# A change to a kernel

A Trainium2 kernel in raw Bass. Each change is traced through the code before it is run; then its result is given, and at the end why.

## The inputs

From the reference program:

~~~python
kernel_name = 'mk_xattn_ffn_d1_seqx_r8_77ffc2'
~~~

The reference program's inputs, by name, type and shape:

~~~text
x: float32 [64, 64, 128]
ctx_1024: float32 [64, 64, 128]
L0_xattn_igate_kernel: float32 [384, 4]
L0_xattn_igate_bias: float32 [4]
L0_xattn_fgate_kernel: float32 [384, 4]
L0_xattn_fgate_bias: float32 [4]
L0_xattn_outnorm_scale: float32 [128]
L0_ffn_Wqkv: float32 [6, 128, 3072]
L0_ffn_q_scale: float32 [6, 64]
L0_ffn_k_scale: float32 [6, 64]
L0_ffn_Wo: float32 [6, 1024, 128]
L0_ffn_ln_g: float32 [6, 128]
L0_ffn_ln_b: float32 [6, 128]
L0_ffn_W1: float32 [6, 128, 682]
L0_ffn_b1: float32 [6, 682]
L0_ffn_W2: float32 [6, 341, 128]
L0_ffn_b2: float32 [6, 128]
~~~

## The kernel

This version passes the check below. Parts that the changes do not touch are left out, as marked.

~~~python
from contextlib import ExitStack
import numpy as np
import concourse.bass as bass
from concourse import mybir
F32 = mybir.dt.float32
F32R = mybir.dt.float32r
BF16 = mybir.dt.bfloat16
I32 = mybir.dt.int32
ALU = mybir.AluOpType
ACT = mybir.ActivationFunctionType
AX_X = mybir.AxisListType.X
NSEQ, S, D = 64, 64, 128
NPAIR = NSEQ // 2
TOK = 2 * S
NTOK = NSEQ * S
NTILE = NPAIR
NQUAD = NTILE // 2
DEPTH, HEADS, DH = 6, 16, 64
INNER = HEADS * DH
XH = 4
XD = D // XH
FF = 341
FCH = [128, 128, FF - 256]
WINDOW = 32
NVEC = 9
MASKED = -1.0e30
MAGIC = float(0x5F3759DF)
WCOL = [0, INNER, 512, INNER + 512, 2 * INNER, 2 * INNER + 512]
UNITS = 8
GSTEPS, SSTEPS, MSTEPS = 12, 14, 32
SCANS = UNITS * GSTEPS
MIXING = SCANS + SSTEPS
def constants():
    half = np.arange(0, DH, 2, dtype=np.float64)
# ... lines 35 to 42 left out
    rot = np.tile(rot, (2, 1, 1)).astype(np.float32).reshape(TOK, 4 * DH)
    i, j = np.arange(S)[:, None], np.arange(S)[None]
    band = np.where((j <= i) & (j >= i - WINDOW), 0.0, MASKED).astype(np.float32)
    band = np.tile(band, (2, 8))
    causal = np.tile(np.where(i <= j, 0.0, MASKED).astype(np.float32), (2, 1))
    return rot, band, causal
def transformer_program(nc, x, ctx_in, wgate, bgate, outnorm, wqkv, qscale, kscale, wo, w1, w2, vec,
                        rot_c, band_c, causal_c, out):
    with ExitStack() as stack:
        def sb(name, shape, dt=F32):
            return stack.enter_context(nc.sbuf_tensor(name, shape, dt))
        def bank(name):
            return stack.enter_context(nc.psum_tensor(name, [128, 512], F32))
        def sem(name):
            return stack.enter_context(nc.semaphore(name))
        QKV = [bank("qkv0"), bank("qkv1")]
        TP = [bank("tp0"), bank("tp1")]
        SC = [bank("sc0"), bank("sc1")]
        OT = [bank("ot0"), bank("ot1")]
        SCX = [SC[0], SC[1], QKV[0], QKV[1]]
# ... lines 63 to 73 left out
        vecs_all = sb("vecs_all", [128, DEPTH * NVEC])
        vecs = sb("vecs", [128, NVEC])
# ... lines 76 to 86 left out
        xs_hi = sb("xs_hi", [128, 256], F32R)
        xs_lo = sb("xs_lo", [128, 256], F32R)
# ... lines 89 to 139 left out
        qkv_mm, t_mm, s_mm, pt_mm, pv_mm, wo_mm = map(sem, ("qkv_mm", "t_mm", "s_mm", "pt_mm", "pv_mm", "wo_mm"))
        mean_mm, var_mm, w1_mm, w2_mm = map(sem, ("mean_mm", "var_mm", "w1_mm", "w2_mm"))
        qk_sq, qkv_evac, qkt_evac, e_exp, pt_evac, ot_evac = map(
            sem, ("qk_sq", "qkv_evac", "qkt_evac", "e_exp", "pt_evac", "ot_evac"))
        fsq_done, fln_done, frs_done, gelu_done, whi_done = map(
            sem, ("fsq_done", "fln_done", "frs_done", "gelu_done", "whi_done"))
        ss_red, newton, qn_ready, u_ready, s_max, s_sub, e_sum, e_inv = map(
            sem, ("ss_red", "newton", "qn_ready", "u_ready", "s_max", "s_sub", "e_sum", "e_inv"))
        resid, xs_half, xs_ready, fx_ready, fc_ready, fn_step, fxn_ready, h_ready, ffn_done = map(
            sem, ("resid", "xs_half", "xs_ready", "fx_ready", "fc_ready", "fn_step", "fxn_ready", "h_ready", "ffn_done"))
        wlo_done, tabs_ready, vec_ready = sem("wlo_done"), sem("tabs_ready"), sem("vec_ready")
        t_done, rot_ready, pn_ready = sem("t_done"), sem("rot_ready"), sem("pn_ready")
        end_mm, end_add = sem("end_mm"), sem("end_add")
        ST = [psm[:, k, :] for k in range(12)]
        HALVES = (slice(0, 64), slice(64, 128))
# ... lines 155 to 158 left out
        def g3(ap, n):
            return ap.rearrange("p (a n) -> p a n", n=n)
# ... lines 161 to 200 left out
        def _(pool):
# ... lines 202 to 208 left out
            gps.affine_select(out=ident[:], in_=ident[:], compare_op=ALU.not_equal, fill=1.0, base=0,
                              pattern=[[-1, 128]], channel_multiplier=1).then_inc(const_made, 1)
            def rotate(n, i, first=False):
                tab = tabs[:, (i % 2) * 2 * DH:(i % 2) * 2 * DH + DH]
                pool.wait_ge(qn_ready, 4 * n + i + 1)
                if not first:
                    pool.wait_ge(t_mm, 4 * n + i - 3)
                gps.tensor_tensor(g3(tr[:, i, :], DH), g3(qn[:, i, :], DH), mid(tab, 8), ALU.mult).then_inc(t_done, 1)
                pool.wait_ge(t_done, 4 * n + i + 1)
                pool.wait_ge(u_ready, 4 * n + i + 1)
                gps.tensor_tensor(tr[:, i, :], tr[:, i, :], ur[:, i, :], ALU.add).then_inc(rot_ready, 1)
            def normalise(m, g):
                pool.wait_ge(e_inv, 2 * m + g + 1)
                gps.tensor_tensor(g3(es[:, g, :], S), g3(es[:, g, :], S), bc(sinv[:, g, :], S),
                                  ALU.mult).then_inc(pn_ready, 1)
            def step(n, a=True, b=True, first=False):
                if b:
                    normalise(n - 1, 0)
                if a:
                    rotate(n, 0, first)
                if b:
                    normalise(n - 1, 1)
                if a:
                    for i in range(1, 4):
                        rotate(n, i, first)
            step(0, b=False, first=True)
            step(1)
            with pool.Fori(0, DEPTH - 1) as L:
                with pool.Fori(1, NQUAD) as q:
                    n = NTILE * L + 2 * q
# ... lines 239 to 249 left out
        def _(pe):
# ... lines 251 to 303 left out
            def project(n, par, i, first=False, layer=None):
                if layer is not None:
                    pe.wait_ge(whi_done, 6 * layer + i + 1)
                    pe.wait_ge(wlo_done, 6 * layer + i + 1)
                if not first or i >= 2:
                    pe.wait_ge(qkv_evac, 6 * n + i - 1)
                bk = QKV[i % 2]
                xh, xl = (t[:, par * 128:(par + 1) * 128] for t in (xs_hi, xs_lo))
                wh, wl = (t[:, WCOL[i]:WCOL[i] + 512] for t in (w_hi, w_lo))
                mm(bk[:], xh, wh, start=True, stop=False)
                mm(bk[:], xh, wl, start=False, stop=False)
                mm(bk[:], xl, wh, start=False, stop=True).then_inc(qkv_mm, 1)
            def transposes(m, i, first):
                if not first and i == 0:
                    pe.wait_ge(pt_evac, 2 * m)
                if i >= 2:
                    pe.wait_ge(qkt_evac, 4 * m + i - 1)
                pe.wait_ge(rot_ready, 4 * m + i + 1)
                for k in range(4):
                    last = nc.tensor.transpose(TP[i % 2][:, k * 128:(k + 1) * 128], tr[:, i, k * 128:(k + 1) * 128], ident[:])
                last.then_inc(t_mm, 1)
            def scores(m, g, first, ffn_before=None):
                if not first:
                    pe.wait_ge(s_sub, 2 * m + g - 1)
                if ffn_before is not None:
                    pe.wait_ge(ffn_done, ffn_before)
                pe.wait_ge(qkt_evac, 4 * m + 2 * g + 2)
                mm(SC[g][:], identb[:], band[:], start=True, stop=True)
                for k in range(4):
                    for s in range(2):
                        for h in range(2):
                            sl, c = HALVES[h], k * 128 + s * 64
                            last = mm(SC[g][sl, c:c + 64], qT[sl, g, k, s * 64:s * 64 + 64],
                                      kT[sl, g, k, s * 64:s * 64 + 64], start=False, stop=True,
                                      skip_group_check=True)
                last.then_inc(s_mm, 1)
            def prob_transposes(m, g, ffn=None):
                if g == 1 and ffn is not None:
                    pe.wait_ge(h_ready, 3 * ffn + 2)
                pe.wait_ge(pn_ready, 2 * m + g + 1)
                for k in range(4):
                    last = nc.tensor.transpose(TP[1 - g][:, k * 128:(k + 1) * 128], es[:, g, k * 128:(k + 1) * 128], ident[:])
                last.then_inc(pt_mm, 1)
            def values(m, g, par, first, ffn=None):
                if g == 0:
                    if not first:
                        pe.wait_ge(resid, m)
                    if ffn is not None:
                        pe.wait_ge(h_ready, 3 * ffn + 3)
                    pe.wait_ge(qkv_evac, 6 * m + 6)
                pe.wait_ge(pt_evac, 2 * m + g + 1)
                if g == 0:
                    carry_wait()
                else:
                    carry_wait(256)
                for k in range(4):
                    for h in range(2):
                        for s in range(2):
                            hd = 8 * g + 2 * k + h
                            last = mm(OT[s][HALVES[h], (4 * g + k) * 64:(4 * g + k) * 64 + 64],
                                      vt[HALVES[s], par, hd * DH:(hd + 1) * DH],
                                      pT[HALVES[s], g, k, h * 64:h * 64 + 64], start=True, stop=True)
                last.then_inc(pv_mm, 1)
            def out_product(w, L):
                pe.wait_ge(ld_wo, 16 * L + 16)
                pe.wait_ge(ot_evac, w + 1)
                for k in range(8):
                    last = mm(OT[0][:, 0:128], wo_s[:, k, :], oT[:, k, :], start=(k == 0), stop=(k == 7))
                last.then_inc(wo_mm, 1)
            def ffn_mean(f):
                pe.wait_ge(fx_ready, f + 1)
                mm(OT[1][:, 0:256], ones[:], fx[:], start=True, stop=True).then_inc(mean_mm, 1)
            def ffn_var(f):
                pe.wait_ge(fsq_done, f + 1)
                mm(OT[1][:, 256:512], ones[:], fsq[:], start=True, stop=True).then_inc(var_mm, 1)
            def ffn_up(f, L):
                pe.wait_ge(ld_ffn, 32 * L + 32)
                pe.wait_ge(fxn_ready, f + 1)
                for bk, parts in ((OT[0], ((1, 0), (1, 1))), (OT[1], ((1, 2), (0, 2))), (TP[0], ((0, 0), (0, 1)))):
                    for k, (gate, c) in enumerate(parts):
                        o = gate * FF + c * 128
                        last = mm(bk[0:FCH[c], k * 256:(k + 1) * 256], w1_s[:, o:o + FCH[c]], fxn[:], start=True, stop=True)
                    last.then_inc(w1_mm, 1)
            def ffn_down(f, m):
                pe.wait_ge(s_sub, 2 * m + 1)
                pe.wait_ge(h_ready, 3 * f + 3)
                for c in range(3):
                    last = mm(SC[0][:, 0:256], w2_s[0:FCH[c], c, :], fh[0:FCH[c], c, :], start=(c == 0), stop=(c == 2))
                last.then_inc(w2_mm, 1)
            def step(n, par, L, a=True, b=True, w=True, f=None, first=False, b_first=False, ffn_before=None, quad=None,
                     layer=None):
                m = n - 1
                if a:
                    if quad is not None:
                        pe.wait_ge(xs_ready, quad + 1)
                    project(n, par, 0, first, layer)
                if w:
                    out_product(n - 2, L)
                if b:
                    transposes(m, 0, b_first)
                    transposes(m, 1, b_first)
                if a:
                    project(n, par, 1, first, layer)
                if b:
                    scores(m, 0, b_first, ffn_before)
                if f is not None:
                    ffn_mean(f)
                if a:
                    project(n, par, 2, first, layer)
                if b:
                    transposes(m, 2, b_first)
                    transposes(m, 3, b_first)
                if a:
                    project(n, par, 3, first, layer)
                if b:
                    scores(m, 1, b_first)
                if f is not None:
                    ffn_var(f)
                if a:
                    project(n, par, 4, first, layer)
                if b:
                    prob_transposes(m, 0)
                if f is not None:
                    ffn_up(f, L)
                if a:
                    project(n, par, 5, first, layer)
                if b:
                    values(m, 0, 1 - par, b_first, f)
                    prob_transposes(m, 1, f)
                    values(m, 1, 1 - par, b_first)
                if f is not None:
                    ffn_down(f, m)
            pe.wait_ge(const_made, 6)
            step(0, 0, 0, b=False, w=False, first=True, quad=0, layer=0)
            step(1, 1, 0, w=False, b_first=True)
            with pe.Fori(0, DEPTH - 1) as L:
                with pe.Fori(1, NQUAD) as q:
                    n, g = NTILE * L + 2 * q, NQUAD * L + q
                    step(n, 0, L, ffn_before=g - 1, quad=g)
                    step(n + 1, 1, L, f=g - 1)
                n, g = NTILE * L + NTILE, NQUAD * L + NQUAD
                step(n, 0, L, ffn_before=g - 1, quad=g, layer=L + 1)
                step(n + 1, 1, L, f=g - 1)
            with pe.Fori(1, NQUAD) as q:
                n, g = NTILE * (DEPTH - 1) + 2 * q, NQUAD * (DEPTH - 1) + q
                step(n, 0, DEPTH - 1, ffn_before=g - 1, quad=g)
                step(n + 1, 1, DEPTH - 1, f=g - 1)
            n, g = DEPTH * NTILE, DEPTH * NQUAD
            step(n, 0, DEPTH - 1, a=False, ffn_before=g - 1)
            out_product(n - 1, DEPTH - 1)
            ffn_mean(g - 1)
            ffn_var(g - 1)
            ffn_up(g - 1, DEPTH - 1)
            ffn_down(g - 1, n - 1)
            for k in range(UNITS):
                pe.wait_ge(ffn_done, g)
                if k >= 2:
                    pe.wait_ge(end_add, k - 1)
# ... lines 462 to 466 left out
        def _(act):
            fn = nc.scalar.activation
            EPS = cst[:, 0:1]
            ONE = cst[:, 1:2]
            act.wait_ge(const_made, 6)
            act.wait_ge(ld_ctx, 32)
            def ln_act(base, meanwhile=None):
                act.wait_ge(chain, base + 3)
                fn(psq[:], st_x[:], ACT.Square).then_inc(chain, 1)
                if meanwhile is not None:
# ... lines 477 to 517 left out
            def split_hi(L, first=False):
                act.wait_ge(ld_wqkv, 16 * L + 16)
                for i in range(6):
                    if not first:
                        act.wait_ge(qkv_mm, 6 * NTILE * L - 5 + i)
                    sl = slice(WCOL[i], WCOL[i] + 512)
                    nc.scalar.copy(w_hi[:, sl], w_raw[:, sl]).then_inc(whi_done, 1)
            def evacuate_qk(n, i, first):
                act.wait_ge(qkv_mm, 6 * n + i + 1)
                if not first or i >= 2:
                    act.wait_ge(ss_red, 4 * n + i - 1)
                fn(sq[:, i % 2, :], QKV[i % 2][:], ACT.Square).then_inc(qk_sq, 1)
                if not first:
                    act.wait_ge(qn_ready, 4 * n + i - 3)
                nc.scalar.copy(raw[:, i, :], QKV[i % 2][:]).then_inc(qkv_evac, 1)
            def evacuate_v(n, i, par, early):
                act.wait_ge(qkv_mm, 6 * n + i + 1)
                if not early and i == 4:
                    act.wait_ge(pv_mm, 2 * n - 2)
                nc.scalar.copy(vt[:, par, (i - 4) * 512:(i - 3) * 512], QKV[i % 2][:]).then_inc(qkv_evac, 1)
            def evacuate_t(m, i, first):
                act.wait_ge(t_mm, 4 * m + i + 1)
                if not first:
                    act.wait_ge(s_mm, 2 * m - 1 + i // 2)
                dst = (qT, kT)[i % 2]
                nc.scalar.copy(dst[:, i // 2, :, :].rearrange("p k n -> p (k n)"), TP[i % 2][:]).then_inc(qkt_evac, 1)
            def exponent(m, g):
                act.wait_ge(s_sub, 2 * m + g + 1)
                fn(es[:, g, :], es[:, g, :], ACT.Exp).then_inc(e_exp, 1)
            def evacuate_pt(m, g, first):
                act.wait_ge(pt_mm, 2 * m + g + 1)
                if not first:
                    act.wait_ge(pv_mm, 2 * m - 1 + g)
                nc.scalar.copy(pT[:, g, :, :].rearrange("p k n -> p (k n)"), TP[1 - g][:]).then_inc(pt_evac, 1)
            def evacuate_ot(m, first):
                act.wait_ge(pv_mm, 2 * m + 2)
                if not first:
                    act.wait_ge(wo_mm, m)
                for s in range(2):
                    last = nc.scalar.copy(oT[:, :, s * 64:s * 64 + 64], g3(OT[s][:], 64))
                last.then_inc(ot_evac, 1)
            def ffn_square(f):
                act.wait_ge(fc_ready, f + 1)
                fn(fsq[:], fc[:], ACT.Square).then_inc(fsq_done, 1)
            def ffn_rstd(f):
                act.wait_ge(var_mm, f + 1)
                fn(fln[:], OT[1][:, 256:512], ACT.Ln, bias=EPS).then_inc(fln_done, 1)
                act.wait_ge(fln_done, f + 1)
                act.wait_ge(fn_step, f)
                fn(frs[:], fln[:], ACT.Exp, scale=-0.5).then_inc(frs_done, 1)
            def ffn_gelu(f, L):
                act.wait_ge(vec_ready, L + 1)
                act.wait_ge(w2_mm, f)
                for c in range(3):
                    if c != 1:
                        act.wait_ge(w1_mm, 3 * f + 1 + c // 2)
                    src = OT[0][:, c * 256:(c + 1) * 256] if c < 2 else OT[1][0:FCH[2], 0:256]
                    fn(fh[0:FCH[c], c, :], src, ACT.Gelu, bias=vecs[0:FCH[c], 6 + c:7 + c]).then_inc(gelu_done, 1)
            def step(n, par, L, a=True, b=True, f=None, first=False, b_first=False, early=False):
                m = n - 1
                if a:
                    evacuate_qk(n, 0, first)
                if b:
                    evacuate_t(m, 0, b_first)
                    evacuate_t(m, 1, b_first)
                if a:
                    evacuate_qk(n, 1, first)
                if f is not None:
                    ffn_square(f)
                if a:
                    evacuate_qk(n, 2, first)
                if b:
                    evacuate_t(m, 2, b_first)
                    evacuate_t(m, 3, b_first)
                if b:
                    exponent(m, 0)
                if a:
                    evacuate_qk(n, 3, first)
                if f is not None:
                    ffn_rstd(f)
                if a:
                    evacuate_v(n, 4, par, early)
                if b:
                    exponent(m, 1)
                    evacuate_pt(m, 0, b_first)
                if f is not None:
                    ffn_gelu(f, L)
                if a:
                    evacuate_v(n, 5, par, early)
                if b:
                    evacuate_pt(m, 1, b_first)
                    evacuate_ot(m, b_first)
            act.wait_ge(small_ready, 1)
            split_hi(0, first=True)
            step(0, 0, 0, b=False, first=True, early=True)
            step(1, 1, 0, b_first=True, early=True)
            with act.Fori(0, DEPTH - 1) as L:
                with act.Fori(1, NQUAD) as q:
                    n, g = NTILE * L + 2 * q, NQUAD * L + q
                    step(n, 0, L)
                    step(n + 1, 1, L, f=g - 1)
                n, g = NTILE * L + NTILE, NQUAD * L + NQUAD
                split_hi(L + 1)
                step(n, 0, L)
                step(n + 1, 1, L, f=g - 1)
            with act.Fori(1, NQUAD) as q:
                n, g = NTILE * (DEPTH - 1) + 2 * q, NQUAD * (DEPTH - 1) + q
                step(n, 0, DEPTH - 1)
                step(n + 1, 1, DEPTH - 1, f=g - 1)
            n, g = DEPTH * NTILE, DEPTH * NQUAD
            step(n, 0, DEPTH - 1, a=False)
            ffn_square(g - 1)
            ffn_rstd(g - 1)
            ffn_gelu(g - 1, DEPTH - 1)
        @block.vector
        def _(dve):
            v = nc.vector
# ... lines 635 to 687 left out
            with dve.Fori(0, UNITS) as u:
# ... lines 689 to 727 left out
                dve.wait_ge(chain, base + 19)
                tt(g3(hmix[:], XD), g3(hmix[:], XD), bc(ST[5], XD), ALU.mult).then_inc(chain, 1)
                dve.wait_ge(chain, base + 20)
                tt(g3(hmix[:], D), g3(hmix[:], D), mid(onorm[:], 4), ALU.mult).then_inc(chain, 1)
                x1 = xtok[:, bass.ds(u * 512, 512)]
                dve.wait_ge(chain, base + 21)
                tt(x1, x1, hmix[:], ALU.add).then_inc(chain, 1)
                ln_dve(base + 22, x1)
            def split_lo(L, first=False):
                for i in range(6):
                    dve.wait_ge(whi_done, 6 * L + i + 1)
                    sl = slice(WCOL[i], WCOL[i] + 512)
                    tt(w_lo[:, sl], w_raw[:, sl], w_hi[:, sl].bitcast(F32), ALU.subtract).then_inc(wlo_done, 1)
            def quad_views(q):
                cols = bass.ds(q * 256, 256) if not isinstance(q, int) else slice(q * 256, q * 256 + 256)
                return xT[0:64, cols], g3(xT[64:128, cols], S)[:, :, 0:S - 1]
            def late(t):
                return g3(t[64:128, :], S)[:, :, 1:S]
            def stationary(q, count, last_tile=None):
                if last_tile is not None:
                    dve.wait_ge(qkv_mm, 6 * last_tile + 6)
                lo, hi = quad_views(q)
                ts(xs_hi[0:64, :], lo, 1.0, None, ALU.mult)
                ts(late(xs_hi), hi, 1.0, None, ALU.mult).then_inc(xs_half, 1)
                dve.wait_ge(xs_half, count + 1)
                tt(xs_lo[0:64, :], lo, xs_hi[0:64, :].bitcast(F32), ALU.subtract)
                tt(late(xs_lo), hi, late(xs_hi[:].bitcast(F32)), ALU.subtract).then_inc(xs_ready, 1)
            def sum_squares(n, i, first):
                dve.wait_ge(qk_sq, 4 * n + i + 1)
                if i == 0 and not first:
                    dve.wait_ge(newton, 12 * n)
                v.tensor_reduce(ss[:, 8 * i:8 * i + 8], g3(sq[:, i % 2, :], DH), AX_X, ALU.add).then_inc(ss_red, 1)
            def norms(n, first):
                y, a, b = nwt[:, 0, :], nwt[:, 1, :], nwt[:, 2, :]
                dve.wait_ge(ss_red, 4 * n + 4)
                ts(ss[:], ss[:], 1e-24, None, ALU.max).then_inc(newton, 1)
                dve.wait_ge(newton, 12 * n + 1)
                ts(seed[:], ss[:].bitcast(I32), 1, None, ALU.logical_shift_right).then_inc(newton, 1)
                dve.wait_ge(newton, 12 * n + 2)
                if not first:
# ... lines 768 to 777 left out
            def scale_qk(n, i, first):
                dve.wait_ge(newton, 12 * n + 12)
                dve.wait_ge(qkv_evac, 6 * n + i + 1)
                if not first:
                    dve.wait_ge(t_done, 4 * n + i - 3)
                tt(g3(qn[:, i, :], DH), g3(raw[:, i, :], DH), bc(rinv[:, 8 * i:8 * i + 8], DH), ALU.mult).then_inc(qn_ready, 1)
                dve.wait_ge(qn_ready, 4 * n + i + 1)
                if not first:
                    dve.wait_ge(rot_ready, 4 * n + i - 3)
                o = (2 * (i % 2) + 1) * DH
                swapped = qn[:, i, :].rearrange("p (h t d) -> p h t d", t=2, d=32)[:, :, ::-1, :]
                tab = tabs[:, o:o + DH].rearrange("p (t d) -> p t d", t=2).unsqueeze(1).broadcast_to([128, 8, 2, 32])
                tt(ur[:, i, :].rearrange("p (h t d) -> p h t d", t=2, d=32), swapped, tab, ALU.mult).then_inc(u_ready, 1)
            def softmax_shift(m, g, first):
                dve.wait_ge(s_mm, 2 * m + g + 1)
                v.tensor_reduce(smax[:, g, :], g3(SC[g][:], S), AX_X, ALU.max).then_inc(s_max, 1)
                dve.wait_ge(s_max, 2 * m + g + 1)
                if not first:
                    dve.wait_ge(pt_mm, 2 * m + g - 1)
                tt(g3(es[:, g, :], S), g3(SC[g][:], S), bc(smax[:, g, :], S), ALU.subtract).then_inc(s_sub, 1)
            def softmax_sum(m, g, first):
                dve.wait_ge(e_exp, 2 * m + g + 1)
                v.tensor_reduce(ssum[:, g, :], g3(es[:, g, :], S), AX_X, ALU.add).then_inc(e_sum, 1)
                dve.wait_ge(e_sum, 2 * m + g + 1)
                if not first:
                    dve.wait_ge(pn_ready, 2 * m + g - 1)
                v.reciprocal(sinv[:, g, :], ssum[:, g, :]).then_inc(e_inv, 1)
            def residual(w, local):
                dve.wait_ge(wo_mm, w + 1)
                cols = bass.ds(local * 128, 128) if not isinstance(local, int) else slice(local * 128, local * 128 + 128)
                tt(xT[:, cols], OT[0][:, 0:128], xT[:, cols], ALU.add).then_inc(resid, 1)
            def ffn_input(f, q):
                dve.wait_ge(resid, 2 * f + 2)
                dve.wait_ge(fc_ready, f)
                lo, hi = quad_views(q)
                ts(fx[0:64, :], lo, 1.0, None, ALU.mult)
                ts(late(fx), hi, 1.0, None, ALU.mult).then_inc(fx_ready, 1)
            def ffn_centre(f):
                dve.wait_ge(mean_mm, f + 1)
                dve.wait_ge(fn_step, f)
                tt(fc[:], OT[1][:, 0:256], fx[:], ALU.subtract).then_inc(fc_ready, 1)
            def ffn_norm(f, L):
                dve.wait_ge(frs_done, f + 1)
                dve.wait_ge(w1_mm, 3 * f)
                stt(fxn[:], fc[:], -1.0, frs[:], ALU.mult, ALU.mult).then_inc(fn_step, 1)
                dve.wait_ge(fn_step, f + 1)
                ts(fxn[:], fxn[:], vecs[:, 0:1], vecs[:, 1:2], ALU.mult, ALU.add).then_inc(fxn_ready, 1)
            def ffn_hidden(f):
                for c in (0, 1, 2):
                    dve.wait_ge(gelu_done, 3 * f + c + 1)
                    if c == 0:
                        dve.wait_ge(w1_mm, 3 * f + 3)
                    rows = slice(0, FCH[c])
                    src = TP[0][rows, c * 256:(c + 1) * 256] if c < 2 else OT[1][rows, 256:512]
                    stt(fh[rows, c, :], src, vecs[rows, 3 + c:4 + c], fh[rows, c, :], ALU.add, ALU.mult).then_inc(h_ready, 1)
            def ffn_residual(f, q):
                dve.wait_ge(w2_mm, f + 1)
                cols = bass.ds(q * 256, 256) if not isinstance(q, int) else slice(q * 256, q * 256 + 256)
                stt(xT[:, cols], SC[0][:, 0:256], vecs[:, 2:3], xT[:, cols], ALU.add, ALU.add).then_inc(ffn_done, 1)
            def new_tables(L, n):
                dve.wait_ge(t_done, 4 * n)
                tt(tabs[:], rot_base[:], scales[:, bass.ds(L, 1), :, :].rearrange("p o a b -> p (o a b)"),
                   ALU.mult).then_inc(tabs_ready, 1)
                dve.wait_ge(tabs_ready, L + 1)
            def step(n, a=True, b=True, w=None, f=None, fq=None, first=False, b_first=False, tables=None, nxt=None):
                m = n - 1
                if a:
                    sum_squares(n, 0, first)
                if w is not None:
                    residual(n - 2, w)
                if f is not None:
                    ffn_input(f, fq)
                if a:
                    sum_squares(n, 1, first)
                if b:
                    softmax_shift(m, 0, b_first)
                if f is not None:
                    ffn_centre(f)
                if a:
                    sum_squares(n, 2, first)
                    sum_squares(n, 3, first)
                if b:
                    softmax_sum(m, 0, b_first)
                if f is not None:
                    ffn_norm(f, None)
                if a:
                    norms(n, first)
                if tables is not None:
                    new_tables(tables, n)
                if b:
                    softmax_shift(m, 1, b_first)
                if a:
                    scale_qk(n, 0, first)
                if b:
                    softmax_sum(m, 1, b_first)
                if a:
                    scale_qk(n, 1, first)
                if f is not None:
                    ffn_hidden(f)
                if a:
                    scale_qk(n, 2, first)
                    scale_qk(n, 3, first)
                if nxt is not None:
                    stationary(*nxt, n)
                if f is not None:
                    ffn_residual(f, fq)
            dve.wait_ge(chain, MIXING + UNITS * MSTEPS)
            dve.wait_ge(tabs_ready, 1)
            stationary(0, 0)
            split_lo(0)
            step(0, b=False, first=True)
            step(1, b_first=True, nxt=(1, 1))
            with dve.Fori(0, DEPTH - 1) as L:
                with dve.Fori(1, NQUAD) as q:
                    n, g = NTILE * L + 2 * q, NQUAD * L + q
                    step(n, w=2 * q - 2)
                    step(n + 1, w=2 * q - 1, f=g - 1, fq=q - 1, nxt=((q + 1) % NQUAD, g + 1))
                n, g = NTILE * L + NTILE, NQUAD * L + NQUAD
                split_lo(L + 1)
                step(n, w=NTILE - 2, tables=L + 1)
                step(n + 1, w=NTILE - 1, f=g - 1, fq=NQUAD - 1, nxt=(1, g + 1))
                dve.wait_ge(ffn_done, g)
                ts(vecs[:], vecs_all[:, bass.ds(L * NVEC + NVEC, NVEC)], 1.0, None, ALU.mult).then_inc(vec_ready, 1)
            with dve.Fori(1, NQUAD - 1) as q:
                n, g = NTILE * (DEPTH - 1) + 2 * q, NQUAD * (DEPTH - 1) + q
                step(n, w=2 * q - 2)
                step(n + 1, w=2 * q - 1, f=g - 1, fq=q - 1, nxt=(q + 1, g + 1))
            n, g = DEPTH * NTILE - 2, DEPTH * NQUAD - 1
            step(n, w=NTILE - 4)
            step(n + 1, w=NTILE - 3, f=g - 1, fq=NQUAD - 2)
            step(n + 2, a=False, w=NTILE - 2)
            residual(n + 1, NTILE - 1)
            ffn_input(g, NQUAD - 1)
            ffn_centre(g)
            ffn_norm(g, None)
            ffn_hidden(g)
            ffn_residual(g, NQUAD - 1)
            for k in range(UNITS):
                dve.wait_ge(end_mm, k + 1)
                sl = slice(k * 512, (k + 1) * 512)
                tt(xtok[:, sl], QKV[k % 2][:], xtok[:, sl], ALU.add).then_inc(end_add, 1)
_ARRAYS = ["x", "ctx", "wgate", "bgate", "outnorm", "wqkv", "qscale", "kscale", "wo", "w1", "w2", "vec", "rot", "band", "causal"]
def kernel(**inputs):
# ... lines 921 to 946 left out
    for name in _ARRAYS:
        arr = _np.ascontiguousarray(a[name])
        arrays[f"in_{name}"] = arr
        args.append(nc.dram_tensor(f"in_{name}", arr.shape, _mybir.dt.from_np(arr.dtype), kind="ExternalInput").ap())
    args.append(nc.dram_tensor("out_x", (NTOK, D), _mybir.dt.float32, kind="ExternalOutput").ap())
# ... lines 952 to 955 left out
~~~

## The check

Each version is built for the chip and then run in the instruction-level simulator with its race detector on. The run must end, and the outputs must be finite and agree with the reference within bounds. A version can fail by a data race, a semaphore race, a deadlock, NaN or inf, wrong values, a read of memory that it has not written, or a refusal by the build. The simulator fills memory that was never written with NaN and refuses most reads of bytes that still belong to an earlier tile.

## Change 1, to the kernel above

~~~diff
--- before.py
+++ after.py
@@ -221,18 +221,19 @@
                 pool.wait_ge(e_inv, 2 * m + g + 1)
                 gps.tensor_tensor(g3(es[:, g, :], S), g3(es[:, g, :], S), bc(sinv[:, g, :], S),
                                   ALU.mult).then_inc(pn_ready, 1)
-            def step(n, a=True, b=True, first=False):
-                if b:
+            def step(n, a=True, b=True, first=False, b_first=False):
+                if b:
+                    rotate(n - 1, 2, b_first)
+                    rotate(n - 1, 3, b_first)
                     normalise(n - 1, 0)
                 if a:
                     rotate(n, 0, first)
                 if b:
                     normalise(n - 1, 1)
                 if a:
-                    for i in range(1, 4):
-                        rotate(n, i, first)
+                    rotate(n, 1, first)
             step(0, b=False, first=True)
-            step(1)
+            step(1, b_first=True)
             with pool.Fori(0, DEPTH - 1) as L:
                 with pool.Fori(1, NQUAD) as q:
                     n = NTILE * L + 2 * q
@@ -314,19 +315,17 @@
                 mm(bk[:], xh, wl, start=False, stop=False)
                 mm(bk[:], xl, wh, start=False, stop=True).then_inc(qkv_mm, 1)
             def transposes(m, i, first):
-                if not first and i == 0:
-                    pe.wait_ge(pt_evac, 2 * m)
+                if not first and i < 2:
+                    pe.wait_ge(pt_evac, 2 * m - i)
                 if i >= 2:
                     pe.wait_ge(qkt_evac, 4 * m + i - 1)
                 pe.wait_ge(rot_ready, 4 * m + i + 1)
                 for k in range(4):
                     last = nc.tensor.transpose(TP[i % 2][:, k * 128:(k + 1) * 128], tr[:, i, k * 128:(k + 1) * 128], ident[:])
                 last.then_inc(t_mm, 1)
-            def scores(m, g, first, ffn_before=None):
+            def scores(m, g, first):
                 if not first:
                     pe.wait_ge(s_sub, 2 * m + g - 1)
-                if ffn_before is not None:
-                    pe.wait_ge(ffn_done, ffn_before)
                 pe.wait_ge(qkt_evac, 4 * m + 2 * g + 2)
                 mm(SC[g][:], identb[:], band[:], start=True, stop=True)
                 for k in range(4):
@@ -337,19 +336,17 @@
                                       kT[sl, g, k, s * 64:s * 64 + 64], start=False, stop=True,
                                       skip_group_check=True)
                 last.then_inc(s_mm, 1)
-            def prob_transposes(m, g, ffn=None):
-                if g == 1 and ffn is not None:
-                    pe.wait_ge(h_ready, 3 * ffn + 2)
+            def prob_transposes(m, g, ffn_before=None):
+                if g == 1 and ffn_before is not None:
+                    pe.wait_ge(ffn_done, ffn_before)
                 pe.wait_ge(pn_ready, 2 * m + g + 1)
                 for k in range(4):
                     last = nc.tensor.transpose(TP[1 - g][:, k * 128:(k + 1) * 128], es[:, g, k * 128:(k + 1) * 128], ident[:])
                 last.then_inc(pt_mm, 1)
-            def values(m, g, par, first, ffn=None):
+            def values(m, g, par, first):
                 if g == 0:
                     if not first:
                         pe.wait_ge(resid, m)
-                    if ffn is not None:
-                        pe.wait_ge(h_ready, 3 * ffn + 3)
                     pe.wait_ge(qkv_evac, 6 * m + 6)
                 pe.wait_ge(pt_evac, 2 * m + g + 1)
                 if g == 0:
@@ -384,77 +381,72 @@
                         o = gate * FF + c * 128
                         last = mm(bk[0:FCH[c], k * 256:(k + 1) * 256], w1_s[:, o:o + FCH[c]], fxn[:], start=True, stop=True)
                     last.then_inc(w1_mm, 1)
-            def ffn_down(f, m):
-                pe.wait_ge(s_sub, 2 * m + 1)
+            def ffn_down(f, scored):
+                pe.wait_ge(s_sub, scored)
                 pe.wait_ge(h_ready, 3 * f + 3)
                 for c in range(3):
                     last = mm(SC[0][:, 0:256], w2_s[0:FCH[c], c, :], fh[0:FCH[c], c, :], start=(c == 0), stop=(c == 2))
                 last.then_inc(w2_mm, 1)
-            def step(n, par, L, a=True, b=True, w=True, f=None, first=False, b_first=False, ffn_before=None, quad=None,
-                     layer=None):
-                m = n - 1
-                if a:
-                    if quad is not None:
-                        pe.wait_ge(xs_ready, quad + 1)
+            def step(n, par, L, a=True, b=True, c=True, f=None, first=False, b_first=False, c_first=False,
+                     ffn_before=None, layer=None):
+                m, t = n - 1, n - 2
+                if a:
+                    pe.wait_ge(xs_ready, n + 1)
                     project(n, par, 0, first, layer)
-                if w:
-                    out_product(n - 2, L)
+                if c:
+                    prob_transposes(t, 0)
+                    prob_transposes(t, 1, ffn_before)
+                if a:
+                    project(n, par, 1, first, layer)
+                if c:
+                    values(t, 0, par, c_first)
                 if b:
                     transposes(m, 0, b_first)
                     transposes(m, 1, b_first)
-                if a:
-                    project(n, par, 1, first, layer)
-                if b:
-                    scores(m, 0, b_first, ffn_before)
-                if f is not None:
-                    ffn_mean(f)
+                if c:
+                    values(t, 1, par, c_first)
                 if a:
                     project(n, par, 2, first, layer)
+                if b:
+                    scores(m, 0, b_first)
+                if c:
+                    out_product(t, L)
                 if b:
                     transposes(m, 2, b_first)
                     transposes(m, 3, b_first)
                 if a:
                     project(n, par, 3, first, layer)
+                if f is not None:
+                    ffn_mean(f)
                 if b:
                     scores(m, 1, b_first)
                 if f is not None:
                     ffn_var(f)
                 if a:
                     project(n, par, 4, first, layer)
-                if b:
-                    prob_transposes(m, 0)
+                    project(n, par, 5, first, layer)
                 if f is not None:
                     ffn_up(f, L)
-                if a:
-                    project(n, par, 5, first, layer)
-                if b:
-                    values(m, 0, 1 - par, b_first, f)
-                    prob_transposes(m, 1, f)
-                    values(m, 1, 1 - par, b_first)
-                if f is not None:
-                    ffn_down(f, m)
+                    ffn_down(f, 2 * m + 1 if b else 2 * m)
             pe.wait_ge(const_made, 6)
-            step(0, 0, 0, b=False, w=False, first=True, quad=0, layer=0)
-            step(1, 1, 0, w=False, b_first=True)
-            with pe.Fori(0, DEPTH - 1) as L:
+            step(0, 0, 0, b=False, c=False, first=True, layer=0)
+            step(1, 1, 0, c=False, b_first=True)
+            step(2, 0, 0, c_first=True)
+            step(3, 1, 0, f=0)
+            with pe.Fori(2, NQUAD) as q:
+                step(2 * q, 0, 0, ffn_before=q - 1)
+                step(2 * q + 1, 1, 0, f=q - 1)
+            with pe.Fori(1, DEPTH) as L:
+                n, g = NTILE * L, NQUAD * L
+                step(n, 0, L - 1, ffn_before=g - 1, layer=L)
+                step(n + 1, 1, L - 1, f=g - 1)
                 with pe.Fori(1, NQUAD) as q:
                     n, g = NTILE * L + 2 * q, NQUAD * L + q
-                    step(n, 0, L, ffn_before=g - 1, quad=g)
+                    step(n, 0, L, ffn_before=g - 1)
                     step(n + 1, 1, L, f=g - 1)
-                n, g = NTILE * L + NTILE, NQUAD * L + NQUAD
-                step(n, 0, L, ffn_before=g - 1, quad=g, layer=L + 1)
-                step(n + 1, 1, L, f=g - 1)
-            with pe.Fori(1, NQUAD) as q:
-                n, g = NTILE * (DEPTH - 1) + 2 * q, NQUAD * (DEPTH - 1) + q
-                step(n, 0, DEPTH - 1, ffn_before=g - 1, quad=g)
-                step(n + 1, 1, DEPTH - 1, f=g - 1)
             n, g = DEPTH * NTILE, DEPTH * NQUAD
             step(n, 0, DEPTH - 1, a=False, ffn_before=g - 1)
-            out_product(n - 1, DEPTH - 1)
-            ffn_mean(g - 1)
-            ffn_var(g - 1)
-            ffn_up(g - 1, DEPTH - 1)
-            ffn_down(g - 1, n - 1)
+            step(n + 1, 1, DEPTH - 1, a=False, b=False, f=g - 1)
             for k in range(UNITS):
                 pe.wait_ge(ffn_done, g)
                 if k >= 2:
@@ -470,6 +462,9 @@
             ONE = cst[:, 1:2]
             act.wait_ge(const_made, 6)
             act.wait_ge(ld_ctx, 32)
+            def exp_ln_tables():
+                nc.scalar.preload_act_table_set("natural_log_exp_and_others")
+            exp_ln_tables()
             def ln_act(base, meanwhile=None):
                 act.wait_ge(chain, base + 3)
                 fn(psq[:], st_x[:], ACT.Square).then_inc(chain, 1)
@@ -563,72 +558,70 @@
                 act.wait_ge(var_mm, f + 1)
                 fn(fln[:], OT[1][:, 256:512], ACT.Ln, bias=EPS).then_inc(fln_done, 1)
                 act.wait_ge(fln_done, f + 1)
-                act.wait_ge(fn_step, f)
                 fn(frs[:], fln[:], ACT.Exp, scale=-0.5).then_inc(frs_done, 1)
             def ffn_gelu(f, L):
                 act.wait_ge(vec_ready, L + 1)
-                act.wait_ge(w2_mm, f)
                 for c in range(3):
                     if c != 1:
                         act.wait_ge(w1_mm, 3 * f + 1 + c // 2)
                     src = OT[0][:, c * 256:(c + 1) * 256] if c < 2 else OT[1][0:FCH[2], 0:256]
                     fn(fh[0:FCH[c], c, :], src, ACT.Gelu, bias=vecs[0:FCH[c], 6 + c:7 + c]).then_inc(gelu_done, 1)
-            def step(n, par, L, a=True, b=True, f=None, first=False, b_first=False, early=False):
-                m = n - 1
+            def step(n, par, L, a=True, b=True, c=True, f=None, first=False, b_first=False, c_first=False, early=False):
+                m, t = n - 1, n - 2
                 if a:
                     evacuate_qk(n, 0, first)
+                if c:
+                    evacuate_pt(t, 0, c_first)
+                    evacuate_pt(t, 1, c_first)
+                if a:
+                    evacuate_qk(n, 1, first)
                 if b:
                     evacuate_t(m, 0, b_first)
                     evacuate_t(m, 1, b_first)
                 if a:
-                    evacuate_qk(n, 1, first)
-                if f is not None:
-                    ffn_square(f)
-                if a:
                     evacuate_qk(n, 2, first)
-                if b:
+                if c:
+                    evacuate_ot(t, c_first)
+                if b:
+                    exponent(m, 0)
                     evacuate_t(m, 2, b_first)
                     evacuate_t(m, 3, b_first)
-                if b:
-                    exponent(m, 0)
                 if a:
                     evacuate_qk(n, 3, first)
                 if f is not None:
+                    ffn_square(f)
+                if a:
+                    evacuate_v(n, 4, par, early)
+                if f is not None:
                     ffn_rstd(f)
                 if a:
-                    evacuate_v(n, 4, par, early)
+                    evacuate_v(n, 5, par, early)
                 if b:
                     exponent(m, 1)
-                    evacuate_pt(m, 0, b_first)
                 if f is not None:
                     ffn_gelu(f, L)
-                if a:
-                    evacuate_v(n, 5, par, early)
-                if b:
-                    evacuate_pt(m, 1, b_first)
-                    evacuate_ot(m, b_first)
+                    exp_ln_tables()
             act.wait_ge(small_ready, 1)
             split_hi(0, first=True)
-            step(0, 0, 0, b=False, first=True, early=True)
-            step(1, 1, 0, b_first=True, early=True)
-            with act.Fori(0, DEPTH - 1) as L:
+            step(0, 0, 0, b=False, c=False, first=True, early=True)
+            step(1, 1, 0, c=False, b_first=True, early=True)
+            step(2, 0, 0, c_first=True)
+            step(3, 1, 0, f=0)
+            with act.Fori(2, NQUAD) as q:
+                step(2 * q, 0, 0)
+                step(2 * q + 1, 1, 0, f=q - 1)
+            with act.Fori(1, DEPTH) as L:
+                n, g = NTILE * L, NQUAD * L
+                split_hi(L)
+                step(n, 0, L - 1)
+                step(n + 1, 1, L - 1, f=g - 1)
                 with act.Fori(1, NQUAD) as q:
                     n, g = NTILE * L + 2 * q, NQUAD * L + q
                     step(n, 0, L)
                     step(n + 1, 1, L, f=g - 1)
-                n, g = NTILE * L + NTILE, NQUAD * L + NQUAD
-                split_hi(L + 1)
-                step(n, 0, L)
-                step(n + 1, 1, L, f=g - 1)
-            with act.Fori(1, NQUAD) as q:
-                n, g = NTILE * (DEPTH - 1) + 2 * q, NQUAD * (DEPTH - 1) + q
-                step(n, 0, DEPTH - 1)
-                step(n + 1, 1, DEPTH - 1, f=g - 1)
             n, g = DEPTH * NTILE, DEPTH * NQUAD
             step(n, 0, DEPTH - 1, a=False)
-            ffn_square(g - 1)
-            ffn_rstd(g - 1)
-            ffn_gelu(g - 1, DEPTH - 1)
+            step(n + 1, 1, DEPTH - 1, a=False, b=False, f=g - 1)
         @block.vector
         def _(dve):
             v = nc.vector
@@ -738,20 +731,21 @@
                     dve.wait_ge(whi_done, 6 * L + i + 1)
                     sl = slice(WCOL[i], WCOL[i] + 512)
                     tt(w_lo[:, sl], w_raw[:, sl], w_hi[:, sl].bitcast(F32), ALU.subtract).then_inc(wlo_done, 1)
-            def quad_views(q):
-                cols = bass.ds(q * 256, 256) if not isinstance(q, int) else slice(q * 256, q * 256 + 256)
+            def views(k, width):
+                cols = bass.ds(k * width, width) if not isinstance(k, int) else slice(k * width, k * width + width)
                 return xT[0:64, cols], g3(xT[64:128, cols], S)[:, :, 0:S - 1]
             def late(t):
                 return g3(t[64:128, :], S)[:, :, 1:S]
-            def stationary(q, count, last_tile=None):
-                if last_tile is not None:
-                    dve.wait_ge(qkv_mm, 6 * last_tile + 6)
-                lo, hi = quad_views(q)
-                ts(xs_hi[0:64, :], lo, 1.0, None, ALU.mult)
-                ts(late(xs_hi), hi, 1.0, None, ALU.mult).then_inc(xs_half, 1)
-                dve.wait_ge(xs_half, count + 1)
-                tt(xs_lo[0:64, :], lo, xs_hi[0:64, :].bitcast(F32), ALU.subtract)
-                tt(late(xs_lo), hi, late(xs_hi[:].bitcast(F32)), ALU.subtract).then_inc(xs_ready, 1)
+            def stationary(n, par, local, early=False):
+                if not early:
+                    dve.wait_ge(qkv_mm, 6 * n - 6)
+                lo, hi = views(local, 128)
+                half = slice(par * 128, par * 128 + 128)
+                ts(xs_hi[0:64, half], lo, 1.0, None, ALU.mult)
+                ts(late(xs_hi[:, half]), hi, 1.0, None, ALU.mult).then_inc(xs_half, 1)
+                dve.wait_ge(xs_half, n + 1)
+                tt(xs_lo[0:64, half], lo, xs_hi[0:64, half].bitcast(F32), ALU.subtract)
+                tt(late(xs_lo[:, half]), hi, late(xs_hi[:, half].bitcast(F32)), ALU.subtract).then_inc(xs_ready, 1)
             def sum_squares(n, i, first):
                 dve.wait_ge(qk_sq, 4 * n + i + 1)
                 if i == 0 and not first:
@@ -808,17 +802,14 @@
                 tt(xT[:, cols], OT[0][:, 0:128], xT[:, cols], ALU.add).then_inc(resid, 1)
             def ffn_input(f, q):
                 dve.wait_ge(resid, 2 * f + 2)
-                dve.wait_ge(fc_ready, f)
-                lo, hi = quad_views(q)
+                lo, hi = views(q, 256)
                 ts(fx[0:64, :], lo, 1.0, None, ALU.mult)
                 ts(late(fx), hi, 1.0, None, ALU.mult).then_inc(fx_ready, 1)
             def ffn_centre(f):
                 dve.wait_ge(mean_mm, f + 1)
-                dve.wait_ge(fn_step, f)
                 tt(fc[:], OT[1][:, 0:256], fx[:], ALU.subtract).then_inc(fc_ready, 1)
-            def ffn_norm(f, L):
+            def ffn_norm(f):
                 dve.wait_ge(frs_done, f + 1)
-                dve.wait_ge(w1_mm, 3 * f)
                 stt(fxn[:], fc[:], -1.0, frs[:], ALU.mult, ALU.mult).then_inc(fn_step, 1)
                 dve.wait_ge(fn_step, f + 1)
                 ts(fxn[:], fxn[:], vecs[:, 0:1], vecs[:, 1:2], ALU.mult, ALU.add).then_inc(fxn_ready, 1)
@@ -839,79 +830,73 @@
                 tt(tabs[:], rot_base[:], scales[:, bass.ds(L, 1), :, :].rearrange("p o a b -> p (o a b)"),
                    ALU.mult).then_inc(tabs_ready, 1)
                 dve.wait_ge(tabs_ready, L + 1)
-            def step(n, a=True, b=True, w=None, f=None, fq=None, first=False, b_first=False, tables=None, nxt=None):
+            def step(n, par, a=True, b=True, w=None, f=None, fq=None, first=False, b_first=False, tables=None, nxt=None):
                 m = n - 1
                 if a:
                     sum_squares(n, 0, first)
+                if b:
+                    scale_qk(m, 2, b_first)
+                    scale_qk(m, 3, b_first)
+                if a:
+                    sum_squares(n, 1, first)
+                    sum_squares(n, 2, first)
+                if b:
+                    softmax_shift(m, 0, b_first)
                 if w is not None:
                     residual(n - 2, w)
                 if f is not None:
                     ffn_input(f, fq)
                 if a:
-                    sum_squares(n, 1, first)
-                if b:
-                    softmax_shift(m, 0, b_first)
+                    sum_squares(n, 3, first)
                 if f is not None:
                     ffn_centre(f)
-                if a:
-                    sum_squares(n, 2, first)
-                    sum_squares(n, 3, first)
                 if b:
                     softmax_sum(m, 0, b_first)
-                if f is not None:
-                    ffn_norm(f, None)
                 if a:
                     norms(n, first)
                 if tables is not None:
                     new_tables(tables, n)
                 if b:
                     softmax_shift(m, 1, b_first)
+                if f is not None:
+                    ffn_norm(f)
                 if a:
                     scale_qk(n, 0, first)
+                    scale_qk(n, 1, first)
                 if b:
                     softmax_sum(m, 1, b_first)
-                if a:
-                    scale_qk(n, 1, first)
                 if f is not None:
                     ffn_hidden(f)
-                if a:
-                    scale_qk(n, 2, first)
-                    scale_qk(n, 3, first)
                 if nxt is not None:
-                    stationary(*nxt, n)
+                    stationary(n + 1, 1 - par, nxt)
                 if f is not None:
                     ffn_residual(f, fq)
             dve.wait_ge(chain, MIXING + UNITS * MSTEPS)
             dve.wait_ge(tabs_ready, 1)
-            stationary(0, 0)
+            stationary(0, 0, 0, early=True)
             split_lo(0)
-            step(0, b=False, first=True)
-            step(1, b_first=True, nxt=(1, 1))
-            with dve.Fori(0, DEPTH - 1) as L:
+            stationary(1, 1, 1, early=True)
+            step(0, 0, b=False, first=True)
+            step(1, 1, b_first=True, nxt=2)
+            step(2, 0, w=0, nxt=3)
+            step(3, 1, w=1, f=0, fq=0, nxt=4)
+            with dve.Fori(2, NQUAD) as q:
+                step(2 * q, 0, w=2 * q - 2, nxt=2 * q + 1)
+                step(2 * q + 1, 1, w=2 * q - 1, f=q - 1, fq=q - 1, nxt=(2 * q + 2) % NTILE)
+            with dve.Fori(1, DEPTH) as L:
+                n, g = NTILE * L, NQUAD * L
+                split_lo(L)
+                step(n, 0, w=NTILE - 2, tables=L, nxt=1)
+                step(n + 1, 1, w=NTILE - 1, f=g - 1, fq=NQUAD - 1, nxt=2)
+                dve.wait_ge(ffn_done, g)
+                ts(vecs[:], vecs_all[:, bass.ds(L * NVEC, NVEC)], 1.0, None, ALU.mult).then_inc(vec_ready, 1)
                 with dve.Fori(1, NQUAD) as q:
                     n, g = NTILE * L + 2 * q, NQUAD * L + q
-                    step(n, w=2 * q - 2)
-                    step(n + 1, w=2 * q - 1, f=g - 1, fq=q - 1, nxt=((q + 1) % NQUAD, g + 1))
-                n, g = NTILE * L + NTILE, NQUAD * L + NQUAD
-                split_lo(L + 1)
-                step(n, w=NTILE - 2, tables=L + 1)
-                step(n + 1, w=NTILE - 1, f=g - 1, fq=NQUAD - 1, nxt=(1, g + 1))
-                dve.wait_ge(ffn_done, g)
-                ts(vecs[:], vecs_all[:, bass.ds(L * NVEC + NVEC, NVEC)], 1.0, None, ALU.mult).then_inc(vec_ready, 1)
-            with dve.Fori(1, NQUAD - 1) as q:
-                n, g = NTILE * (DEPTH - 1) + 2 * q, NQUAD * (DEPTH - 1) + q
-                step(n, w=2 * q - 2)
-                step(n + 1, w=2 * q - 1, f=g - 1, fq=q - 1, nxt=(q + 1, g + 1))
-            n, g = DEPTH * NTILE - 2, DEPTH * NQUAD - 1
-            step(n, w=NTILE - 4)
-            step(n + 1, w=NTILE - 3, f=g - 1, fq=NQUAD - 2)
-            step(n + 2, a=False, w=NTILE - 2)
-            residual(n + 1, NTILE - 1)
-            ffn_input(g, NQUAD - 1)
-            ffn_centre(g)
-            ffn_norm(g, None)
-            ffn_hidden(g)
-            ffn_residual(g, NQUAD - 1)
+                    step(n, 0, w=2 * q - 2, nxt=2 * q + 1)
+                    step(n + 1, 1, w=2 * q - 1, f=g - 1, fq=q - 1, nxt=(2 * q + 2) % NTILE)
+            n, g = DEPTH * NTILE, DEPTH * NQUAD
+            step(n, 0, a=False, w=NTILE - 2)
+            step(n + 1, 1, a=False, b=False, w=NTILE - 1, f=g - 1, fq=NQUAD - 1)
             for k in range(UNITS):
                 dve.wait_ge(end_mm, k + 1)
                 sl = slice(k * 512, (k + 1) * 512)
~~~

### Trace

1. Diff, in order.
   - Pool `step`: rotations 2 and 3 of tile n-1 move to the start of step n (`tr`, `qn`, `ur`; `t_done`, `rot_ready`).
   - PE `transposes`: `pt_evac` waits for i = 0 and 1 (TP banks). `scores`, `prob_transposes` and `values`: `ffn_done` moves and the `h_ready` waits go.
   - `ffn_down`: `s_sub` bound is passed in. PE `step`: third stage for t = n-2; `xs_ready` per tile.
   - ACT: table preload; `fn_step` and `w2_mm` waits go; stages reordered.
   - DVE: `stationary` per tile into half `par`; the `fc_ready`, `fn_step` and `w1_mm` waits go; stages reordered; loops re-peeled.

2. Pool counts. Step 0 issues rotations (0,0),(0,1). Step 1 issues (0,2),(0,3), then (1,0),(1,1). `t_done` and `rot_ready` still rise in the order 4n+i+1. DVE issues `scale_qk` in the same order, so `qn_ready` and `u_ready` agree. `rotate(1,0)` waits `t_mm` ≥ 1, from `transposes(0,0)` in PE step 1. Part of the Pool loop is left out; calls through the same `step` keep the sequence, and `a=False` still finishes tile n-1.

3. Is `rinv` overwritten before the deferred `scale_qk(m,2)`, `(m,3)`? Both stand before `norms(n)` in DVE step n, and `dve.wait_ge(qn_ready, 4 * n + i + 1)` in each waits for completion of the multiply that read it. `raw[:, 2]` is guarded by `act.wait_ge(qn_ready, 4 * n + i - 3)`, which for i = 2 is 4(n-1)+3, the deferred scale. `new_tables(L, n)` waits `t_done` ≥ 4n, all table multiplies through tile n-1, and Pool runs the last two at the start of its step n. No fault.

4. TP banks. With t = m-1, `prob_transposes(t,0)` uses TP[1] and its evacuation makes `pt_evac` 2m-1; `(t,1)` uses TP[0] and makes 2m. `pt_evac ≥ 2 * m - i` gives 2m for TP[0] and 2m-1 for TP[1], which match. Before `prob_transposes(t,0/1)`, the last q/k transposes are evacuated because `scores(t,1)` waited `qkt_evac` 4t+4. After an FFN step, TP[0] holds `ffn_up` products; `ffn_down` waited `h_ready` 3f+3 on PE before the next step, so the removed `h_ready` waits are covered. `ffn_up` writes TP[0] after `scores(m,1)`, or in the last step after `values(t,1)`, which waited `pt_evac` 2t+2.

5. OT banks. `values(t,0)` waits `resid` ≥ t, so OT[0] is read out; FFN reads of OT[0] and OT[1] ended before `h_ready`. `out_product` waits `ot_evac` t+1, so `ffn_mean` into OT[1] follows the evacuation. `ffn_var` waits `fsq_done`, which follows `fc_ready`, DVE's read of OT[1]. `ffn_up` waits `fxn_ready`, behind `frs_done` and `resid` 2f+2. In `ffn_hidden`, c = 2 reads OT[1] only after `gelu_done` 3f+3, so ACT and DVE do not share that bank. The Trainium skill's PSUM page says any two engines in one bank and quadrant at once collide; these waits keep them apart.

6. SC[0]. `ffn_down` with b waits `s_sub` 2m+1, the shift of (m,0). In the final step m = 192, so 2m = 384, exactly two for each of 192 tiles. The next even step waits `ffn_done` inside `prob_transposes(t,1)`, before `scores(m,0)`. Values: step 3 runs f=0 and step 4 waits 1; step 32L+1 runs f=16L-1 and q=1 waits 16L; q=15 runs 16L+14 and the next layer waits 16L+15; the final one waits 95 after f=94. All match.

7. `vt`: tile t has the parity of n, so `par` is right. `evacuate_v(n,4)` waits `pv_mm` 2n-2 = 2t+2, and PE issues `values(t,1)` before `project(n,4)`. Step 2 waits 2, supplied there. `pT`, `oT`, `qT` and `kT` keep per-tile counts and the same increment order.

8. Removed FFN waits.
   - `fx`: `ffn_centre(f-1)` waited `mean_mm`; its own read is behind `fc_ready`, to ACT, to PE, to `s_mm`, which DVE meets before `ffn_input(f)`.
   - `fc`: `ffn_norm(f-1)` waited `fn_step` f itself.
   - `fxn`: `ffn_hidden(f-1)` waited `w1_mm` 3f.
   - `frs`: ACT's `ffn_gelu(f-1)` waited `w1_mm`, behind `fxn_ready`, behind `fn_step`.
   - `fh`: PE waited `ffn_done` ≥ f in the even step before; ACT then waits `var_mm` f+1 ahead of the gelu.
   Each removed wait is implied.

9. `stationary(n+1)` waits `qkv_mm` ≥ 6n, all projections of tile n-1, which used the same half. Steps 0 and 1 fill both halves, early. `xs_half` and `xs_ready` reach n+1 for tile n; PE waits n+1. At a layer edge step 32L-1 takes local 0 and step 32L takes local 1: quad 0, whose FFN residual is long finished and ordered through PE's `ffn_done`. The surplus call for tile 192 waits 1146, which tiles 0 to 190 supply, and no later printed line reads its result. `late(xs_hi[:, half])` covers two 64-column groups, matching `hi`; shapes agree.

10. Deadlock trace of a middle odd step n. ACT's qk0 lets DVE do `sum_squares(n,0)` and the deferred scales; ACT's qk2 needs `qn_ready` 4n-1, now available. PE's `out_product` needs `evacuate_ot`, which follows qk2 only. `exponent(m,0)` needs DVE's shift after `sum_squares(n,2)`; `scores(m,0)` precedes `out_product` on PE. Transposes 2 and 3 need Pool's rotations, fed by those scales. Then qk3, `ffn_centre`, `ffn_square`, `ffn_var`, project 4, v4, `ffn_rstd`, `ffn_norm`; projects 5 and v5 precede `exponent(m,1)`; `ffn_up`, gelu, hidden, down. No cycle appears.

11. Layer edges. `split_hi(L)` waits `qkv_mm` 192L-5+i, project i of tile 32L-1; `split_lo` follows `whi_done`. Steps 32L and 32L+1 use weights L-1 for `out_product` and the FFN, and L for projections. `vec_ready` L is asked for there; `vecs` changes after `ffn_done` 16L. The reload waits are left out.

12. `preload_act_table_set("natural_log_exp_and_others")`: the Trainium skill's ScalarE page lists this set with exp and ln. Gelu lies in another set, and the same page says the back end places a load before activations that need one. The preload touches no tile.

13. No fault is found. The riskiest new access is `transposes(m,1)` into TP[1] between `values(t,0)` and `values(t,1)`, closed by `pe.wait_ge(pt_evac, 2 * m - i)`. What remains is the partly unseen loader, norms and constants. The forecast is a pass.

Verdict before the run: it passes the check (chance of passing: 84 in 100).

### Result

The version passed the check.

## Why change 1 passed

A near version deadlocked:

~~~text
DeadlockException: Deadlock detected!
simulate(): machine quiescent with 14 timeline(s) still parked — deadlock:
  The program has branches, so an instruction said to be still to come may never run.
  Core 0: PE is stuck at I-2583 (EventSemaphore, just before kernel.py:388): s_sub (Sem138) is 384 and must be >= 385. Everything found on this core that adds to it has run; DVE I-5551 (TensorTensor, kernel.py:791) is the last in program order.
  Core 0: ACT is stuck at I-5599 (EventSemaphore, just after kernel.py:466): barrier
~~~

From that version to this one:

~~~diff
--- before.py
+++ after.py
@@ -382,6 +382,6 @@
                         last = mm(bk[0:FCH[c], k * 256:(k + 1) * 256], w1_s[:, o:o + FCH[c]], fxn[:], start=True, stop=True)
                     last.then_inc(w1_mm, 1)
-            def ffn_down(f, m):
-                pe.wait_ge(s_sub, 2 * m + 1)
+            def ffn_down(f, scored):
+                pe.wait_ge(s_sub, scored)
                 pe.wait_ge(h_ready, 3 * f + 3)
                 for c in range(3):
@@ -428,5 +428,5 @@
                 if f is not None:
                     ffn_up(f, L)
-                    ffn_down(f, m)
+                    ffn_down(f, 2 * m + 1 if b else 2 * m)
             pe.wait_ge(const_made, 6)
             step(0, 0, 0, b=False, c=False, first=True, layer=0)
~~~

The place where it could most easily have broken is the final drain step. PE runs `step(n + 1, 1, DEPTH - 1, a=False, b=False, f=g - 1)` with n = 192, so inside it m = 192, a tile that does not exist. `softmax_shift` runs for tiles 0 to 191, twice each, so `s_sub` ends at 384.

`ffn_down(f, 2 * m + 1 if b else 2 * m)` asks for 2 × 192 = 384 there. That count arrives, and it covers every read of `SC[0]` by the shift before the FFN product overwrites the bank. With `b` true the bound stays at 2m + 1, the shift of (m, 0), which the same step supplies.

The near version passed `m` and waited `pe.wait_ge(s_sub, 2 * m + 1)`, which is 385. Its message gives exactly this: PE held at `s_sub (Sem138) is 384 and must be >= 385`, with every adder found on the core already run. In the kernel before the change the drain called `ffn_down(g - 1, n - 1)`, so m was 191 and the bound was 383.

The rule comes from the code and the message: a wait must not exceed the total of increments that are ever made. The near version never ends in the simulator; on a chip, not run, it would likely hang.

The trace in hindsight. The forecast was right. Step 6 decided it: it recounted 2m = 384 against two shifts for each of 192 tiles, the count that the near version misses by one.

Three details are false. Step 3: "all table multiplies through tile n-1". `t_done` counts the Pool multiplies alone; DVE's own reads of `tabs` raise `u_ready`, and stand earlier on DVE's queue, ahead of the `newton` increments that DVE waits for in `norms(n)` before `new_tables`. Step 10: "which follows qk2 only". On ACT `evacuate_ot` also follows the `evacuate_pt` calls and `evacuate_t(m, 0)` and `evacuate_t(m, 1)`, and it waits `pv_mm` 2t + 2, which `values(t, 1)` supplies before `out_product`. Step 9: "Steps 0 and 1 fill both halves, early". The two early `stationary` calls, for tiles 0 and 1, stand before DVE's `step(0, 0, b=False, first=True)`; step 0 fills nothing, and step 1 fills tile 2 with the wait.

Steps 2 and 11 rest partly on left-out Pool and reload lines. The pass settles the deadlock question of step 10 and the counts of those left-out lines in the simulator.

To carry over. When a software pipeline gains a stage and its drain calls the common step with stages switched off, evaluate each wait bound at the drain's tile index against the total of increments the producing loop ever makes.
